# A change to a kernel

A Trainium2 kernel in raw Bass. Each change is traced through the code before it is run; then its result is given, and at the end why.

## The inputs

From the reference program:

~~~python
kernel_name = 'mk_recurrent_d2_jaxref_r8_6437e5'
~~~

The reference program's inputs, by name, type and shape:

~~~text
L0_attn_hidden_states: float32 [4, 1024, 256]
L0_attn_Wq: float32 [256, 256]
L0_attn_bq: float32 [256]
L0_attn_Wk: float32 [128, 256]
L0_attn_bk: float32 [128]
L0_attn_Wv: float32 [128, 256]
L0_attn_bv: float32 [128]
L0_attn_Wo: float32 [256, 256]
L0_attn_bo: float32 [256]
L0_attn_rand_matrix: float32 [8, 16]
L0_ffn_wg: float32 [8, 256]
L0_ffn_w1: float32 [8, 256, 352]
L0_ffn_w2: float32 [8, 176, 256]
L1_attn_Wq: float32 [256, 256]
L1_attn_bq: float32 [256]
L1_attn_Wk: float32 [256, 256]
L1_attn_bk: float32 [256]
L1_attn_Wv: float32 [256, 256]
L1_attn_bv: float32 [256]
L1_attn_Wo: float32 [256, 256]
L1_attn_bo: float32 [256]
L1_ffn_gate_w: float32 [16, 256]
L1_ffn_expert_gate_up: float32 [16, 352, 256]
L1_ffn_expert_down: float32 [16, 256, 176]
L1_ffn_shared_gate_up: float32 [1408, 256]
L1_ffn_shared_down: float32 [256, 704]
L1_ffn_shared_gate_vec: float32 [1, 256]
~~~

## The kernel

This version passes the check below. Parts that the changes do not touch are left out, as marked.

~~~python
from contextlib import ExitStack, contextmanager
import concourse.bass as bass
from concourse import mybir
F32 = mybir.dt.float32
F32R = mybir.dt.float32r
ALU = mybir.AluOpType
ACT = mybir.ActivationFunctionType
AX = mybir.AxisListType
P = 128
BATCH, SEQ, HID = 4, 1024, 256
TOKENS = BATCH * SEQ
TILES = TOKENS // P
KT = HID // P
CHUNK = 512
CHUNKS = TOKENS // CHUNK
TPC = CHUNK // P
HEADS, D = 16, 16
# ... lines 18 to 21 left out
POS_TILES = SEQ // P
EPS = 1e-5
NEG = -1e30
# ... lines 25 to 29 left out
RW1 = E1 + 2
# ... lines 31 to 41 left out
GH = 4
GROUPS = HEADS // GH
STRIP, VW = 32, D + 1
QK_TILES = 2 * HID // P
STACK = P - 2
APART = 4
ROUNDS = GROUPS * BATCH
LEFT0 = 20
SPAN = SEQ // CHUNK
RING0 = 18
LOADS = 5
SPARE = 2 * RING0 * HID + KT * W0
@contextmanager
def phase(nc, shared=None):
    if shared is not None:
        yield shared
        return
    with Scope() as ctx:
        ctx.callback(nc.all_engine_barrier, sem_only=True)
        ctx.callback(ctx.clear, nc)
        with nc.Block(no_gpsimd_drain=True) as block:
            yield ctx, block
# ... lines 64 to 74 left out
def new_semaphore(nc, ctx, name):
    handle = ctx.enter_context(nc.semaphore(name))
    ctx.numbers.append(handle.num)
    return handle
class Steps:
    def __init__(self, eng, sem):
        self.eng, self.sem, self.n, self.base = eng, sem, 0, 0
# ... lines 82 to 85 left out
def three_passes(pe, out, w_hi, w_lo, x_hi, x_lo, kt, first=True, last=True, check=False):
    n = 0
    for k in range(kt):
        for w, x in ((w_hi, x_hi), (w_hi, x_lo), (w_lo, x_hi)):
            ins = pe.matmul(out, w(k), x(k), start=first and n == 0, stop=last and n == 3 * kt - 1,
                            skip_group_check=check)
            n += 1
    return ins
# ... lines 94 to 101 left out
def split_weights(nc, tag, pairs, loads, scale=(), shared=None, blank=None, blanked=None):
# ... lines 103 to 105 left out
            def _(dve):
                dve.memset(blank.bitcast(F32), 0.0).then_inc(blanked, 1)
# ... lines 108 to 112 left out
        def _(sp):
            for dst, src in loads:
                sp.dma_start(dst, src).then_inc(w_in, 16)
        @block.vector
        def _(dve):
            dve.wait_ge(w_in, 16 * len(loads))
            for dst, src, factor in scale:
                dve.tensor_scalar(dst, src, factor, None, ALU.mult).then_inc(scaled, 1)
            if scale:
                dve.wait_ge(scaled, len(scale))
            for raw, hi, lo in pairs:
                dve.tensor_copy(hi, raw).then_inc(hi_done, 1)
            for n, (raw, hi, lo) in enumerate(pairs):
                dve.wait_ge(hi_done, n + 1)
                dve.tensor_tensor(lo, raw, hi.bitcast(F32), ALU.subtract).then_inc(lo_done, 1)
            if pairs:
                dve.wait_ge(lo_done, len(pairs))
# ... lines 130 to 134 left out
        for lag, stage in stages:
            if lag <= n < tiles + lag:
                stage(n - lag, (n - lag) % POS_TILES, (n - lag) // POS_TILES)
    whole = tiles // POS_TILES
# ... lines 139 to 166 left out
        def sb(name, shape, dt=F32):
            return ctx.enter_context(nc.sbuf_tensor(f"{tag}_{name}", shape, dt))
        def sem(name):
            return new_semaphore(nc, ctx, f"{tag}_{name}")
# ... lines 171 to 174 left out
        self.logits, self.tile_ids, self.pos, self.wts, self.te = logits, tile_ids, pos, wts, te
# ... lines 176 to 179 left out
        self.need, self.whole, self.more, self.ends, self.base = (sb(x, [P, E]) for x in ("need", "whole", "more", "ends", "base"))
# ... lines 181 to 185 left out
        self.steps, self.shifted, self.soft_done, self.cum_done, self.prefix_done, self.prefix_out, self.rank_done, self.slots_done = (
            sem(x) for x in ("steps", "shifted", "soft_done", "cum_done", "prefix_done", "prefix_out", "rank_done", "slots_done"))
# ... lines 188 to 200 left out
        logits, left, used, cum, same, rank, wts = self.logits, self.left, self.used, self.cum, self.same, self.rank, self.wts
        top, one, total, need, whole, more, ends, base = (self.top, self.one, self.total, self.need, self.whole, self.more, self.ends,
                                                          self.base)
# ... lines 204 to 314 left out
def first_attention(nc, a, x_v, x_sb, rows, mean_rstd, xs_dram, logits, w_raw, XT_hi, XT_lo, w_all, bias, cos, sin, rblk, ident,
                    before, every, tile_ids, o_dram, pos, wts, te, sent):
    NQ, NQK, NV = HEADS * D, QK_HEADS * D, KV_HEADS * D
    NVE = NV + E0
    BATCHED, GROUP, PAIR = 4, 4, 2
    BESIDE, RING = 3 * POS_TILES, RING0
    QUADS, PAIRS = TILES // GROUP, TILES // PAIR
    with phase(nc) as (ctx, block):
        def sem(name):
            return new_semaphore(nc, ctx, f"fa_{name}")
        def sb(name, shape, dt=F32):
# ... lines 326 to 332 stand in the diff
        turns, whole = (sb(x, [P, 2, QK_HEADS, RF]) for x in ("turns", "whole"))
        apart = sb("apart", [P, 2, HEADS, KV_HEADS, RF])
# ... lines 335 to 340 left out
        psT, psO = ps("psT", [P, CHUNK], 2), ps("psO", [P, CHUNK], 2)
        psQ, psV, psR, psP = (ps(x, [P, CHUNK], 1)[0] for x in ("psQ", "psV", "psR", "psP"))
# ... lines 343 to 391 left out
            sp.dma_start(tile_ids, a["tile_ids"].rearrange("(a n) -> a n", a=1)[:, 0:SLOTS1]).then_inc(ids_in, 16)
# ... lines 393 to 576 left out
        def _(pool):
            def rotate(t, i, b):
# ... lines 579 to 585 stand in the diff
                    sin_i = sin[:, i, half * RF:half * RF + RF].unsqueeze(1).broadcast_to([P, QK_HEADS, RF])
                    other = (1 - half) * RF
# ... lines 588 to 594 stand in the diff
            pool.wait_ge(trig_in, 32)
            for n in range(TILES + 2 * POS_TILES):
# ... lines 597 to 700 left out
        self.X, = spans(arena, (2, KT, CHUNK))
        self.w_raw, = spans(arena[:, self.RAW * WE:], (MIDS, WT))
# ... lines 703 to 705 left out
def project_beside_experts(nc, tag, o_tile, scale, s_keep, s_dram, w_dram, E, NT, te, w_hi, w_lo, xs_dram, ys_dram, ident, bufs,
# ... lines 707 to 709 left out
    FIRST = POS_TILES * -(-(E + LAG) // POS_TILES)
    def projected(n):
        return range(PAIR * n, PAIR * (n + 1)) if 0 <= n < E else ()
    with phase(nc) as (ctx, block):
        def sem(name):
            return new_semaphore(nc, ctx, f"{tag}_{name}")
        def sb(name, shape, dt=F32):
            return ctx.enter_context(nc.sbuf_tensor(f"{tag}_{name}", shape, dt))
        def ps(name):
            return [ctx.enter_context(nc.psum_tensor(f"{tag}_{name}{i}", [P, CHUNK], F32)) for i in range(2)]
# ... lines 720 to 726 left out
        psT, psU, psH, psY = ps("psT"), ps("psU"), ps("psH"), ps("psY")
        oT_done, oT_out, s_done, s_out, hiw_done, low_done = (
            sem(x) for x in ("oT_done", "oT_out", "s_done", "s_out", "hiw_done", "low_done"))
# ... lines 730 to 781 left out
            def _(pool):
                for j in range(LEFT0):
                    pool.wait_ge(oT_done, j * 4 // 3 + 1)
                    send(pool, pos, TOP0, rows, xs_dram, sent, TILES * TOP0 - LEFT0 + j)
# ... lines 786 to 904 left out
        def _(dve):
# ... lines 906 to 942 left out
            dve.wait_ge(bo_in, 16)
            in_steps(dve, (LAG, x_low), (LAG + 1, gated), (LAG + 2, h_low), tiles=NT, first=FIRST, beside=beside)
# ... lines 945 to 956 stand in the diff
        def sb(name, shape, dt=F32):
            return ctx.enter_context(nc.sbuf_tensor(f"gp_{name}", shape, dt))
        def ps(name, shape, n):
            return [ctx.enter_context(nc.psum_tensor(f"gp_{name}{i}", shape, F32)) for i in range(n)]
        y, c = sb("y", [P, R, TOP0, HID]), sb("c", [P, BUFS, HID])
        XT_hi, XT_lo = sb("XT_hi", [P, KT, RING, CHUNK], F32R), sb("XT_lo", [P, KT, RING, CHUNK], F32R)
# ... lines 963 to 969 stand in the diff
            sem(x) for x in ("first_done", "comb_done", "gate_done", "mul_done", "sum_done", "eps_done", "root_done", "rstd_done",
                             "xn_done", "xT_done", "hi_done", "lo_done", "v_done", "v_out", "logits_out", "pads_done", "qk_done",
                             "qkhi_out", "qklo_out", "xT_out"))
        x1_stored = [sem(f"x1_stored{i}") for i in range(KEPT)]
        saved = [sem(f"saved{i}") for i in range(RING)]
# ... lines 975 to 983 stand in the diff
        @block.gpsimd
# ... lines 985 to 990 stand in the diff
                gather(pool, y_dram, pos, y[:, t % R, :, :], t, TOP0, got[t % R])
            def product(t):
                pool.wait_ge(gate_done, t + 1)
                pool.tensor_tensor(s_sb[:, t, :], s_sb[:, t, :], c[:, t % BUFS, :], ALU.mult).then_inc(mul_done, 1)
            steps((0, rows), (2, product))
        @block.vector
        def _(dve):
            def combine(t):
# ... lines 999 to 1010 left out
            def inverse_root(t):
# ... lines 1012 to 1015 left out
            def normalise(t):
                dve.wait_ge(rstd_done, t // TPC + 1)
                dve.wait_ge(x1_stored[t % KEPT], 16 * (t // KEPT + 1))
                dve.tensor_scalar(x_sb[:, t, :], x_sb[:, t, :], mean_rstd[:, t, 0:1], mean_rstd[:, t, 1:2], ALU.subtract, ALU.mult)\
# ... lines 1020 to 1026 stand in the diff
                if t >= BUFS:
                    dve.wait_ge(v_stored[t % BUFS], t // BUFS * 16)
                dve.tensor_tensor(v_st[:, t % BUFS, :, 0:D], psV[t % 2][:, 0:HID].rearrange("p (h d) -> p h d", d=D),
                                  bias_v[:].rearrange("p (h d) -> p h d", d=D), ALU.add).then_inc(v_out, 1)
            def qk_low_half(k):
                m = k % BUFS
                dve.wait_ge(qkhi_out, k + 1)
                if k >= BUFS:
# ... lines 1035 to 1043 stand in the diff
                act.wait_ge(got[t % R], 16 * TOP0 * (t // R + 1))
                if t >= BUFS:
                    act.wait_ge(mul_done, t - BUFS + 1)
                act.activation(c[:, t % BUFS, :], y[:, t % R, 0, :], ACT.Copy, scale=wts[:, t, 0:1]).then_inc(first_done, 1)
# ... lines 1048 to 1059 left out
            def high_half(t):
                act.wait_ge(xT_done, t + 1)
                g = t // TPC
# ... lines 1063 to 1069 stand in the diff
                m = k % BUFS
                act.wait_ge(qk_done, k + 1)
                if k >= BUFS:
                    act.wait_ge(qk_stored[m], k // BUFS * 32)
                act.activation(qk_hi[:, m, :], psK[m][:], ACT.Identity, bias=bias_qk[:, m:m + 1]).then_inc(qkhi_out, 1)
            act.activation(first_slot[1].rearrange("p h (t n) -> p (h t) n", n=P), ident[:, :].unsqueeze(1).broadcast_to([P, GH * POS_TILES, P]),
                           ACT.Copy, scale=0.0).then_inc(zeroed, 1)
            steps((1, first), (2, gate), (4, root), (BASE, high_half), (BASE + 2, keep_logits),
                  (BASE + QK_LAG, qk_high_half))
        @block.tensor
        def _(pe):
# ... lines 1081 to 1087 left out
            def values_and_logits(t):
# ... lines 1089 to 1092 left out
                             lambda k: w_vr[0][:, k, :], lambda k: w_vr[1][:, k, :], KT).then_inc(v_done, 1)
            def features(k):
                g, m = divmod(k, QK_TILES)
                if m == 0:
                    pe.wait_ge(lo_done, (g + 1) * TPC)
                if k >= BUFS:
                    pe.wait_ge(qklo_out, k - (BUFS - 1))
# ... lines 1100 to 1106 stand in the diff
                sp.wait_ge(sum_done, t + 1)
                sp.dma_start(x1_dram[t], x_sb[:, t, :]).then_inc(x1_stored[t % KEPT], 16)
            def save(t):
# ... lines 1110 to 1113 left out
            def store_v(t):
                sp.wait_ge(v_out, t + 1)
                sp.dma_start(v_dram[t], v_st[:, t % BUFS, :, :].rearrange("p h c -> p (h c)")).then_inc(v_stored[t % BUFS], 16)
            def store_qk(k):
                (g, m), b = divmod(k, QK_TILES), k // POS_TILES
                side, rows = m // KT, slice(m % KT * P, m % KT * P + P)
                first = g % SPAN * CHUNK
                sp.wait_ge(qklo_out, k + 1)
# ... lines 1122 to 1133 stand in the diff
                sp.wait_ge(saved[i], 16 * len(range(i, CHUNKS, RING)))
            for b in range(BUFS):
                sp.wait_ge(v_stored[b], 16 * TILES // BUFS)
                sp.wait_ge(qk_stored[b], 32 * TILES // BUFS)
def shared_and_gate(nc, tag, w_dram, xt_dram, y_dram, pos, wts, got, sig, x_dram, s_dram, out_dram, early, shared=None):
    NM = MIDS
    with phase(nc, shared) as (ctx, block):
        def sem(name):
            return new_semaphore(nc, ctx, f"{tag}_{name}")
        def sb(name, shape, dt=F32):
            return ctx.enter_context(nc.sbuf_tensor(f"{tag}_{name}", shape, dt))
        R, raw, X = len(got), early.w_raw, early.X
# ... lines 1146 to 1152 left out
        psG, psU = ([ctx.enter_context(nc.psum_tensor(f"{tag}_{n}{i}", [P, CHUNK], F32)) for i in range(2)] for n in ("psG", "psU"))
        psY = [ctx.enter_context(nc.psum_tensor(f"{tag}_psY{i}", [P, TPC, HID], F32)) for i in range(2)]
# ... lines 1155 to 1194 left out
        def _(pool):
            def rows(m):
                t, k = divmod(m, TOP1)
                if t >= R and k == 0:
                    pool.wait_ge(part_done, (t - R + 1) * (TOP1 - 1))
                pool.indirect_dma_start(y[:, t % R, k, :], None, y_dram, bass.IndirectOffsetOnAxis(pos[:, t, k:k + 1], 0)).then_inc(got[t % R], 16)
            for n in range(N):
                for half, done in enumerate((up_done, lo_done)):
                    if n or half:
                        pool.wait_ge(done, n + half)
                    for m in range(2 * PACE * n + PACE * half, 2 * PACE * n + PACE * (half + 1)):
                        if m % 4 != 3 and m // 4 * 3 + m % 4 < TILES * TOP1:
                            rows(m // 4 * 3 + m % 4)
# ... lines 1208 to 1361 left out
def load_stacks(sp, qk_dram, n, QS, KS, loaded):
    rows = qk_dram[:, :, n, :, :].rearrange("c s (r h) n -> s r c (h n)", h=GH)
    for half in range(2):
# ... lines 1365 to 1371 stand in the diff
        def sem(name):
            return new_semaphore(nc, ctx, f"ca_{name}")
        def sb(name, shape, dt=F32):
            return ctx.enter_context(nc.sbuf_tensor(f"ca_{name}", shape, dt))
        QS, KS = ([x] for x in first_slot)
        VA = sb("VA", [P, SLOTS, POS_TILES, GH * VW])
        for i in range(1, SLOTS):
            QS.append(sb(f"QS{i}", [P, GH, SEQ], F32R))
# ... lines 1380 to 1399 stand in the diff
        OT = sb("OT", [P, CHUNK])
        rsum = sb("rsum", [P, TPC, GH])
        waited = sb("waited", [1, PTS + 1])
        masked_row = sb("masked_row", [P, 3, CHUNK])
        o_sb = sb("o_sb", [P, 2, TPC, GH, D])
        BANKS = 3
        psM = [ctx.enter_context(nc.psum_tensor(f"ca_psM{i}", [P, CHUNK], F32)) for i in range(BANKS)]
# ... lines 1407 to 1415 stand in the diff
        ao_stored = [sem("ao_stored0"), sem("ao_stored1")]
        routing = Routing(nc, ctx, "r1", logits, E1, TOP1, 0.0, SLOTS1, 5, tile_ids, pos, wts, te)
        PIECES, PREFIX = routing.PIECES, routing.PREFIX
        FRONT = PREFIX % NS + NS - WHOLE + 1
        PREFIXED, PREFIX_STEP = divmod(PREFIX - FRONT - 1, NS)
# ... lines 1421 to 1425 left out
            at = n * NS + s + FRONT
            return at if at < PIECES else None
# ... lines 1428 to 1437 stand in the diff
            def pull_values(n):
                sp.dma_start(VA[:, n % SLOTS, :, :], values[n // GROUPS, n % GROUPS]).then_inc(stack_in[n % SLOTS], 16)
            def pull(n):
                slot = n % SLOTS
                if n >= SLOTS:
                    sp.wait_ge(s_done, (n - SLOTS + 1) * (GH * NS))
                load_stacks(sp, qk_dram, n, QS[slot], KS[slot], stack_in[slot])
                if n >= SLOTS:
                    sp.wait_ge(pv_done, (n - SLOTS + 1) * NS)
                pull_values(n)
# ... lines 1448 to 1458 left out
            def load_early(n):
                for s in sent:
# ... lines 1461 to 1477 stand in the diff
                if n:
# ... lines 1479 to 1488 left out
        def _(pool):
# ... lines 1490 to 1493 left out
            def cuts(n):
                for s in range(NS):
                    off = steps[s][2]
                    pool.wait_ge(exp_done, n * (GH * NS) + GH * s + GH)
                    if s in cut_steps:
                        diagonal = PT[:, s % PTS, :, off:off + P]
                        pool.tensor_tensor(waited[:, s % PTS:s % PTS + 1], waited[:, PTS:], waited[:, PTS:], ALU.mult).then_inc(cut_done, 1)
                        pool.affine_select(out=diagonal, in_=diagonal, compare_op=ALU.is_ge, fill=0.0, base=0,
                                           pattern=[[0, GH], [1, P]], channel_multiplier=-1).then_inc(cut_done, 1)
# ... lines 1503 to 1510 left out
        @block.vector
        def _(dve):
# ... lines 1513 to 1520 stand in the diff
                    for h in range(nh):
                        ins = dve.tensor_tensor_reduce(masked_row[:, (n * NU + u) % BANKS, h * w:(h + 1) * w], bank[:, h * w:(h + 1) * w], mask_row[:, CHUNK - w:CHUNK], 1.0, NEG,
                                                       ALU.add, ALU.max, part[:, k0 // CHUNK, h0 + h, qt:qt + 1])
                    ins.then_inc(unit_out, 1)
                else:
# ... lines 1526 to 1532 stand in the diff
                dve.tensor_copy(maxima[:, :, 0:TPC], lower[:, :, 0:TPC]).then_inc(whole_done, 1)
                dve.tensor_tensor(maxima[:, :, TPC:], lower[:, :, TPC:], upper, ALU.max).then_inc(whole_done, 1)
            def negate(n):
                dve.wait_ge(mT_done, n + 1)
                if n:
                    slot_of_last(n)
                dve.tensor_scalar(m_f[:, :], psX[0:NR, 0:P], -1.0, None, ALU.mult).then_inc(m_neg, 1)
                dve.wait_ge(m_neg, n + 1)
                dve.tensor_copy(m_hi[:, :], m_f[:, :]).then_inc(mhi_done, 1)
                dve.wait_ge(mhi_done, n + 1)
                dve.tensor_tensor(m_lo[:, :], m_f[:, :], m_hi[:, :].bitcast(F32), ALU.subtract).then_inc(mlo_done, 1)
            def slot_of_last(n):
                dve.wait_ge(s_done, (n - 1) * (GH * NS) + 1)
            def divide(n, c):
# ... lines 1547 to 1549 left out
                dve.wait_ge(sum_done, n * SPAN + c + 1)
                if n:
                    dve.wait_ge(ao_stored[c], n * 16)
# ... lines 1553 to 1559 stand in the diff
                    divide(n - 1, 1)
                if s == USE[0]:
# ... lines 1562 to 1566 left out
                for k in todo[1:]:
                    unit(*k)
# ... lines 1569 to 1583 stand in the diff
            divide(ROUNDS - 1, 1)
        @block.scalar
        def _(act):
            def collect(n, c):
                act.wait_ge(pv_done, n * NS + last_step[c] + 1)
                if n or c:
                    act.wait_ge(oT_done, n * SPAN + c)
                act.activation(OT[:, :], psO[:, :], ACT.Copy).then_inc(ot_out, 1)
            def exps(n):
                for s, (c, kt, off) in enumerate(steps):
                    if n * NS + s >= PTS:
                        act.wait_ge(pv_done, n * NS + s - (PTS - 1))
                    for h in range(GH):
                        act.wait_ge(s_done, n * (GH * NS) + GH * s + h + 1)
                        act.activation(PT[:, s % PTS, h, off:CHUNK], psS[(GH * s + h) % BANKS][:, off:CHUNK], ACT.Exp)\
                           .then_inc(exp_done, 1)
                        if h == 1 and s == COPY[1] and n:
# ... lines 1601 to 1606 stand in the diff
                exps(n)
            collect(ROUNDS - 1, 1)
        @block.tensor
        def _(pe):
# ... lines 1611 to 1618 stand in the diff
                ins.then_inc(unit_done, 1)
            def transpose_maxima(n):
                pe.wait_ge(whole_done, n * 2 + 2)
# ... lines 1622 to 1646 left out
            def transpose_out(n, c):
# ... lines 1648 to 1652 left out
                else:
                    pe.wait_ge(o_out, n * SPAN)
                for q in range(TPC):
# ... lines 1656 to 1662 stand in the diff
                        unit(*todo[h])
                for k in todo[GH:]:
# ... lines 1665 to 1669 left out
                if n == PREFIXED and s == PREFIX_STEP:
                    pe.wait_ge(o_out, n * SPAN)
                    routing.sum_prefixes(pe, psX, before, every)
                if s == WHOLE and n + 1 < ROUNDS:
# ... lines 1674 to 1691 stand in the diff
            for s in range(NS - LAG, NS):
                values(ROUNDS - 1, s)
            transpose_out(ROUNDS - 1, 1)
def build(nc, a, out):
# ... lines 1696 to 1701 left out
    qk_dram = dram("qk_scratch", [2, 2, ROUNDS, GH * D, SEQ])
    v_dram = dram("v_scratch", [TILES, P, HEADS * VW])
    m_dram = dram("m_scratch", [2, GH * POS_TILES, P])
    ao_dram = dram("ao_scratch", [ROUNDS, POS_TILES, P, GH * D])
    x1_dram = dram("x1_scratch", [TILES, P, HID])
    xt_dram = dram("xt_scratch", [CHUNKS, P, KT, CHUNK])
# ... lines 1708 to 1712 left out
    with Scope() as top:
        top.callback(top.clear, nc)
        def sb(ctx, name, shape, dt=F32):
            return ctx.enter_context(nc.sbuf_tensor(name, shape, dt))
        ident = sb(top, "ident", [P, P])
        pos = [sb(top, f"pos{n}", [P, TILES, k], mybir.dt.uint32) for n, k in enumerate((TOP0, TOP1))]
        wts = [sb(top, f"wts{n}", [P, TILES, k]) for n, k in enumerate((TOP0, TOP1))]
        te = [sb(top, f"te{n}", [1, s], mybir.dt.int32) for n, s in enumerate((SLOTS0, SLOTS1))]
# ... lines 1721 to 1724 left out
        got = [[new_semaphore(nc, top, f"got{n}_{i}") for i in range(4 + 4 * n)] for n in range(2)]
        first_in = new_semaphore(nc, top, "first_in")
        with ExitStack() as held:
            mean_rstd = sb(held, "mean_rstd", [P, TILES, 2])
# ... lines 1729 to 1734 stand in the diff
                s0 = sb(first, "s0", [P, TILES, HID])
                xn = s0
                with ExitStack() as c3:
                        w_raw = sb(c3, "wqkvr0_raw", [P, KT, W0])
                        XT_hi, XT_lo, w_high = spans(spare[:, :], (RING0, HID), (RING0, HID), (KT, W0))
# ... lines 1740 to 1761 left out
                b_raw, bias_qk, bias_v = (sb(first, "b_raw", [P, QK_TILES]), sb(first, "bias_qk", [P, QK_TILES]),
                                          sb(first, "bias_v", [P, HID]))
                with phase(nc) as middle:
                    zeroed = new_semaphore(nc, middle[0], "gp_zeroed")
                    split_weights(nc, "w1", [(w_raw[:, :, 0:2 * HID], wqk[0][:], wqk[1][:]),
                                             (w_raw[:, :, 2 * HID:], wvr[0][:], wvr[1][:])],
                                  [(w_raw[:], a["wqkvr1"]), (b_raw[:], a["bias_qk1"]),
                                   (bias_v[:], a["bias_v1"].partition_broadcast(P))],
                                  scale=[(w_raw[:, :, 0:HID], w_raw[:, :, 0:HID], 0.25), (bias_qk[:, 0:KT], b_raw[:, 0:KT], 0.25),
# ... lines 1771 to 1780 stand in the diff
            w_hi, w_lo = sb(c, "ffn1_hi", [P, E1, WE], F32R), sb(c, "ffn1_lo", [P, E1, WE], F32R)
            def load_shared(sp):
                for g in range(2):
                    for k in range(KT):
                        sp.dma_start(early.X[:, g, k, :], xt_dram[g, :, k]).then_inc(early.xt_in[g][k], 16)
                for w in range(early.WB):
                    sp.dma_start(early.w_raw[:, w, :], a["shared1"][w]).then_inc(early.w_in[w], 16)
# ... lines 1788 to 1805 stand in the diff
    from concourse.bass_utils import run_bass_kernel_spmd
    w = {k: np.asarray(v) for k, v in inputs.items()}
# ... lines 1808 to 1818 left out
        both = np.concatenate([gate[:, last:], up[:, last:]], 1)
# ... lines 1820 to 1841 left out
    a["tile_ids"] = np.arange(SLOTS1, dtype=np.float32)
# ... lines 1843 to 1859 left out
~~~

## The check

Each version is built for the chip and then run in the instruction-level simulator with its race detector on. The run must end, and the outputs must be finite and agree with the reference within bounds. A version can fail by a data race, a semaphore race, a deadlock, NaN or inf, wrong values, a read of memory that it has not written, or a refusal by the build. The simulator fills memory that was never written with NaN and refuses most reads of bytes that still belong to an earlier tile.

## Change 1, to the kernel above

~~~diff
--- before.py
+++ after.py
@@ -326,7 +326,8 @@
             return ctx.enter_context(nc.sbuf_tensor(f"fa_{name}", shape, dt))
         def ps(name, shape, n):
             return [ctx.enter_context(nc.psum_tensor(f"fa_{name}{i}", shape, F32)) for i in range(n)]
-        qk, rot_a, rot_b, rot, sq, rotT = (sb(x, [P, 2, NQK]) for x in ("qk", "rot_a", "rot_b", "rot", "sq", "rotT"))
+        qk, rot, sq, rotT = (sb(x, [P, 2, NQK]) for x in ("qk", "rot", "sq", "rotT"))
+        rot_a, rot_b = sb("rot_a", [P, NQK]), sb("rot_b", [P, NQK])
         v = sb("v", [P, TILES, NV])
         n2, inv = sb("n2", [P, POS_TILES, QK_HEADS]), sb("inv", [P, POS_TILES, QK_HEADS])
         p_sb = sb("p_sb", [P, POS_TILES, QK_HEADS, RF])
@@ -579,7 +580,9 @@
                 pool.wait_ge(qk_out, t + 1)
                 if late(t, 2):
                     pool.wait_ge(rotT_done, t - 1)
-                q3, a3, b3 = (x[:, i % 2, :].rearrange("p (h d) -> p h d", d=D) for x in (qk, rot_a, rot_b))
+                if t >= 1:
+                    pool.wait_ge(rot_done, t)
+                q3, a3, b3 = (x.rearrange("p (h d) -> p h d", d=D) for x in (qk[:, i % 2, :], rot_a[:, :], rot_b[:, :]))
                 cos_i = cos[:, i, :].unsqueeze(1).broadcast_to([P, QK_HEADS, D])
                 pool.tensor_tensor(a3, q3, cos_i, ALU.mult).then_inc(rot_parts, 1)
                 for half in range(2):
@@ -588,7 +591,7 @@
                     pool.tensor_tensor(b3[:, :, half * RF:half * RF + RF], q3[:, :, other:other + RF], sin_i, ALU.mult)\
                         .then_inc(rot_parts, 1)
                 pool.wait_ge(rot_parts, t * 3 + 3)
-                pool.tensor_tensor(rot[:, i % 2, :], rot_a[:, i % 2, :], rot_b[:, i % 2, :], ALU.add).then_inc(rot_done, 1)
+                pool.tensor_tensor(rot[:, i % 2, :], rot_a[:, :], rot_b[:, :], ALU.add).then_inc(rot_done, 1)
             pool.memset(ones[:].bitcast(F32), 1.0).then_inc(ones_done, 1)
             pool.memset(blank[:, :], 0.0).then_inc(ones_done, 1)
             routing.ranks(pool)
@@ -945,12 +948,21 @@
 def gather(pool, y_dram, pos, dst, tile, TOP, got):
     for k in range(TOP):
         pool.indirect_dma_start(dst[:, k, :], None, y_dram, bass.IndirectOffsetOnAxis(pos[:, tile, k:k + 1], 0)).then_inc(got, 16)
+MAXIMA_UNITS = [(qt, k0, w, h0, min(CHUNK // w, GH)) for qt in range(POS_TILES)
+                for k0, w in [(k, min(CHUNK, (qt + 1) * P - k)) for k in range(0, (qt + 1) * P, CHUNK)]
+                for h0 in range(0, GH, min(CHUNK // w, GH))]
 def gate_and_project(nc, y_dram, pos, wts, got, x_sb, s_sb, x1_dram, mean_rstd, logits, w_qk, w_vr, bias_qk, bias_v, ident,
-                     qk_dram, v_dram, xt_dram, first_slot, first_in, zeroed, shared=None):
+                     qk_dram, v_dram, xt_dram, first_slot, first_in, zeroed, mask_row, masked_row, part, shared=None):
     BUFS, RING, KEPT = 4, 3, 8
     R, BASE, QK_LAG = len(got), 8, 5
     assert BUFS == TPC == QK_TILES and R == BUFS
-    NV = HID + RW1
+    NV, NU = HID + RW1, len(MAXIMA_UNITS)
+    FETCH, UNITS_AT, LAST = BASE + QK_LAG + 1 + SPAN * QK_TILES + 1, 27, TILES + BASE + QK_LAG
+    assert FETCH < UNITS_AT
+    def units_of(n):
+        wide = 2 * (LAST - UNITS_AT)
+        halves = [range(NU * k // wide, NU * (k + 1) // wide) for k in (2 * (n - UNITS_AT), 2 * (n - UNITS_AT) + 1)]
+        return halves if UNITS_AT <= n < LAST else [(), ()]
     with phase(nc, shared) as (ctx, block):
         def sem(name):
             return new_semaphore(nc, ctx, f"gp_{name}")
@@ -963,7 +975,9 @@
         XT = sb("XT", [P, KT, RING, CHUNK])
         v_st = sb("v_st", [P, BUFS, HEADS, VW])
         qk_hi, qk_lo = sb("qk_hi", [P, BUFS, CHUNK], F32R), sb("qk_lo", [P, BUFS, CHUNK], F32R)
-        psT, psV, psK = ps("psT", [P, HID], 2), ps("psV", [P, CHUNK], 2), ps("psK", [P, CHUNK], BUFS)
+        psT, psV, psK = ps("psT", [P, 2, HID], 1), ps("psV", [P, CHUNK], 2), ps("psK", [P, CHUNK], BUFS)
+        psT, (psM,) = [psT[0][:, i, :] for i in range(2)], ps("psM", [P, CHUNK], 1)
+        unit_done, unit_out, mask_blank, mask_done = (sem(x) for x in ("unit_done", "unit_out", "mask_blank", "mask_done"))
         count, aggr_step = tile_statistics(nc, ctx, "ln1", x_sb, mean_rstd)
         (first_done, comb_done, gate_done, mul_done, sum_done, eps_done, root_done, rstd_done, xn_done, xT_done, hi_done, lo_done,
          v_done, v_out, logits_out, pads_done, qk_done, qkhi_out, qklo_out, xT_out) = (
@@ -975,9 +989,11 @@
         v_stored = [sem(f"v_stored{i}") for i in range(BUFS)]
         qk_stored = [sem(f"qk_stored{i}") for i in range(BUFS)]
         def steps(*stages):
-            for n in range(TILES + max(lag for lag, _ in stages)):
+            for n in range(TILES + max(lag for lag, _ in stages if lag is not None)):
                 for lag, stage in stages:
-                    if lag <= n < TILES + lag:
+                    if lag is None:
+                        stage(n)
+                    elif lag <= n < TILES + lag:
                         stage(n - lag)
         def columns(XT, t, k=slice(None)):
             return XT[:, k, t // TPC % RING, t % TPC * P:t % TPC * P + P]
@@ -985,6 +1001,11 @@
         def _(pool):
             for b in range(BUFS):
                 pool.memset(v_st[:, b, :, D:VW], 1.0).then_inc(pads_done, 1)
+            pool.memset(mask_row[:, :], 0.0).then_inc(mask_blank, 1)
+            pool.wait_ge(mask_blank, 1)
+            diagonal = mask_row[:, CHUNK - P:CHUNK]
+            pool.affine_select(out=diagonal, in_=diagonal, compare_op=ALU.is_ge, fill=NEG, base=0,
+                               pattern=[[-1, P]], channel_multiplier=1).then_inc(mask_done, 1)
             def rows(t):
                 if t >= R:
                     pool.wait_ge(comb_done, t - R + 1)
@@ -1020,7 +1041,7 @@
                    .then_inc(xn_done, 1)
             def low_half(t):
                 dve.wait_ge(hi_done, t + 1)
-                dve.tensor_tensor(columns(XT_lo, t), psT[t % 2][:].rearrange("p (k n) -> p k n", k=KT),
+                dve.tensor_tensor(columns(XT_lo, t), psT[t % 2].rearrange("p (k n) -> p k n", k=KT),
                                   columns(XT_hi, t).bitcast(F32), ALU.subtract).then_inc(lo_done, 1)
             def values(t):
                 dve.wait_ge(v_done, t + 1)
@@ -1035,9 +1056,28 @@
                     dve.wait_ge(qk_stored[m], k // BUFS * 32)
                 dve.scalar_tensor_tensor(qk_lo[:, m, :], psK[m][:], bias_qk[:, m:m + 1], qk_hi[:, m, :].bitcast(F32),
                                          ALU.add, ALU.subtract).then_inc(qklo_out, 1)
+            def unit(u):
+                qt, k0, w, h0, nh = MAXIMA_UNITS[u]
+                dve.wait_ge(unit_done, u + 1)
+                if k0 + w == (qt + 1) * P:
+                    for h in range(nh):
+                        ins = dve.tensor_tensor_reduce(masked_row[:, h * w:(h + 1) * w], psM[:, h * w:(h + 1) * w], mask_row[:, CHUNK - w:CHUNK],
+                                                       1.0, NEG, ALU.add, ALU.max, part[:, k0 // CHUNK, h0 + h, qt:qt + 1])
+                else:
+                    ins = dve.tensor_reduce(part[:, k0 // CHUNK, h0:h0 + nh, qt], psM[:, 0:nh * w].rearrange("p (h k) -> p h k", h=nh), AX.X,
+                                            ALU.max)
+                ins.then_inc(unit_out, 1)
+            def units_before(n):
+                if n == UNITS_AT:
+                    dve.wait_ge(mask_done, 1)
+                for u in units_of(n - 1)[1]:
+                    unit(u)
+            def units_behind(n):
+                for u in units_of(n)[0]:
+                    unit(u)
             dve.wait_ge(pads_done, BUFS)
-            steps((5, inverse_root), (BASE, normalise), (BASE + 1, low_half), (1, combine), (BASE + 2, values), (3, residual),
-                  (BASE + QK_LAG + 1, qk_low_half))
+            steps((5, inverse_root), (BASE, normalise), (BASE + 1, low_half), (None, units_before), (1, combine), (BASE + 2, values),
+                  (3, residual), (None, units_behind), (BASE + QK_LAG + 1, qk_low_half))
         @block.scalar
         def _(act):
             def first(t):
@@ -1063,7 +1103,7 @@
                 if g >= RING and t % TPC == 0:
                     act.wait_ge(qk_done, (g - RING + 1) * QK_TILES)
                     act.wait_ge(saved[g % RING], 16 * (g // RING))
-                act.activation(columns(XT, t), psT[t % 2][:].rearrange("p (k n) -> p k n", k=KT), ACT.Copy).then_inc(xT_out, 1)
+                act.activation(columns(XT, t), psT[t % 2].rearrange("p (k n) -> p k n", k=KT), ACT.Copy).then_inc(xT_out, 1)
                 act.wait_ge(xT_out, t + 1)
                 act.activation(columns(XT_hi, t), columns(XT, t), ACT.Copy).then_inc(hi_done, 1)
             def qk_high_half(k):
@@ -1100,7 +1140,23 @@
                 three_passes(pe, psK[m][:], lambda j: w_qk[0][:, j, m * P:(m + 1) * P],
                              lambda j: w_qk[1][:, j, m * P:(m + 1) * P], lambda j: XT_hi[:, j, g % RING, :],
                              lambda j: XT_lo[:, j, g % RING, :], KT).then_inc(qk_done, 1)
-            steps((BASE, transpose), (BASE + 1, values_and_logits), (BASE + QK_LAG, features))
+            def unit(u):
+                qt, k0, w, h0, nh = MAXIMA_UNITS[u]
+                if u == 0:
+                    pe.wait_ge(first_in, 16 * (LOADS - 1))
+                else:
+                    pe.wait_ge(unit_out, u)
+                for h in range(nh):
+                    ins = pe.matmul(psM[:, h * w:(h + 1) * w], first_slot[0][0:STACK, h0 + h, qt * P:(qt + 1) * P],
+                                    first_slot[1][0:STACK, h0 + h, k0:k0 + w], start=True, stop=True, skip_group_check=True)
+                ins.then_inc(unit_done, 1)
+            def units_before(n):
+                for u in units_of(n)[0]:
+                    unit(u)
+            def units_behind(n):
+                for u in units_of(n)[1]:
+                    unit(u)
+            steps((BASE, transpose), (BASE + 1, values_and_logits), (None, units_before), (BASE + QK_LAG, features), (None, units_behind))
         @block.sync
         def _(sp):
             def keep(t):
@@ -1122,12 +1178,13 @@
                 for half, st in enumerate((qk_hi, qk_lo)):
                     dst = qk_dram[half, side].rearrange("(b g) r n -> b (g r) n", g=GROUPS)[b, rows, first:first + CHUNK]
                     sp.dma_start(dst, st[:, m, :].bitcast(F32)).then_inc(qk_stored[m], 16)
-            steps((3, keep), (BASE + 2, save), (BASE + 2, store_v), (BASE + QK_LAG + 1, store_qk))
-            sp.wait_ge(zeroed, 2)
-            for m in range(QK_TILES):
-                sp.wait_ge(qk_stored[m], 32 * SPAN)
-                sp.wait_ge(v_stored[m], 16 * POS_TILES // BUFS)
-            load_stacks(sp, qk_dram, 0, first_slot[0], first_slot[1], first_in)
+            def fetch(n):
+                if n == FETCH:
+                    sp.wait_ge(zeroed, 2)
+                    for m in range(QK_TILES):
+                        sp.wait_ge(qk_stored[m], 32 * SPAN)
+                    load_stacks(sp, qk_dram, 0, first_slot[0], first_slot[1], first_in)
+            steps((3, keep), (BASE + 2, save), (BASE + 2, store_v), (BASE + QK_LAG + 1, store_qk), (None, fetch))
             for i in range(KEPT):
                 sp.wait_ge(x1_stored[i], 16 * TILES // KEPT)
             for i in range(RING):
@@ -1365,7 +1422,7 @@
         sp.dma_start(QS[half:P:APART, :, :].rearrange("p h n -> p (h n)").bitcast(F32),
                      rows[0, :, half:half + 1, :].broadcast_to([D, 2, GH * SEQ])).then_inc(loaded, 16)
         sp.dma_start(KS[half:P:APART, :, :].rearrange("p h n -> p (h n)").bitcast(F32), rows[1]).then_inc(loaded, 16)
-def causal_attention(nc, qk_dram, v_dram, ident, mask_row, m_dram, ao_dram, logits, before, every, tile_ids, pos, wts, te,
+def causal_attention(nc, qk_dram, v_dram, ident, mask_row, part, m_dram, ao_dram, logits, before, every, tile_ids, pos, wts, te,
                      sig, rows, xs_dram, sent, early, o_tile, wo_dram, bo_dram, w_dram, first_slot, first_in):
     SLOTS, PTS, LAG = 3, 3, 2
     with phase(nc) as (ctx, block):
@@ -1380,20 +1437,22 @@
             KS.append(sb(f"KS{i}", [P, GH, SEQ], F32R))
         one_rows = sb("one_rows", [2, P])
         PT = sb("PT", [P, PTS, GH, CHUNK])
-        units = [(qt, k0, w, h0, min(CHUNK // w, GH)) for qt in range(POS_TILES)
-                 for k0, w in [(k, min(CHUNK, (qt + 1) * P - k)) for k in range(0, (qt + 1) * P, CHUNK)]
-                 for h0 in range(0, GH, min(CHUNK // w, GH))]
+        units = MAXIMA_UNITS
         NU = len(units)
         steps = [(c, kt, max(kt * P - c * CHUNK, 0)) for c in range(SPAN) for kt in range((c + 1) * TPC)]
         NS = len(steps)
         cut_steps = [s for s, (c, kt, _) in enumerate(steps) if kt * P >= c * CHUNK]
-        WHOLE, FIRST = 7, NU * 7 // 16
+        WHOLE, FIRST, FIRST_STEP = 7, NU * 7 // 16, 2
         ahead = [list(range(FIRST + (NU - FIRST) * s // WHOLE, FIRST + (NU - FIRST) * (s + 1) // WHOLE)) if s < WHOLE else
                  list(range(FIRST * (s - WHOLE) // (NS - WHOLE), FIRST * (s - WHOLE + 1) // (NS - WHOLE))) for s in range(NS)]
         assert NS * GH % SLOTS == 0 and NS % PTS == 0
+        ahead_first = [list(range(NU * max(s - FIRST_STEP, 0) // (WHOLE - FIRST_STEP), NU * max(s + 1 - FIRST_STEP, 0) // (WHOLE - FIRST_STEP)))
+                       for s in range(WHOLE)] + ahead[WHOLE:]
+        def units_ahead(n, s):
+            later = n + 1 + s // WHOLE
+            return [(later, u) for u in (ahead if n else ahead_first)[s]] if later < ROUNDS else []
         COPY, TURN, USE = (WHOLE - 1, 2), (WHOLE + 2, 3), (WHOLE + 3, 4)
         last_step = [max(s for s, (c, _, _) in enumerate(steps) if c == cc) for cc in range(SPAN)]
-        part = sb("part", [P, SPAN, GH, POS_TILES])
         maxima = sb("maxima", [P, GH, POS_TILES])
         NR = GH * POS_TILES
         m_f, m_hi, m_lo = sb("m_f", [NR, P]), sb("m_hi", [NR, P], F32R), sb("m_lo", [NR, P], F32R)
@@ -1407,9 +1466,9 @@
         psS = [ctx.enter_context(nc.psum_tensor(f"ca_psS{i}", [P, CHUNK], F32)) for i in range(BANKS)]
         psO = ctx.enter_context(nc.psum_tensor("ca_psO", [P, CHUNK], F32))
         psX = ctx.enter_context(nc.psum_tensor("ca_psX", [P, CHUNK], F32))
-        (ones_done, zeros_done, filled, unit_done, unit_out, whole_done, mT_done, m_neg, mhi_done, mlo_done, s_done, exp_done, cut_done, pv_done,
+        (ones_done, zeros_done, keys_zeroed, filled, unit_done, unit_out, whole_done, mT_done, m_neg, mhi_done, mlo_done, s_done, exp_done, cut_done, pv_done,
          ot_out, oT_done, sum_done, o_out, m_kept, blank_done) = (sem(x) for x in (
-             "ones_done", "zeros_done", "filled", "unit_done", "unit_out", "whole_done", "mT_done", "m_neg", "mhi_done", "mlo_done",
+             "ones_done", "zeros_done", "keys_zeroed", "filled", "unit_done", "unit_out", "whole_done", "mT_done", "m_neg", "mhi_done", "mlo_done",
              "s_done", "exp_done", "cut_done", "pv_done", "ot_out", "oT_done", "sum_done", "o_out", "m_kept", "blank_done"))
         stack_in = [first_in] + [sem(f"stack_in{i}") for i in range(1, SLOTS)]
         m_in = [sem(f"m_in{i}") for i in range(SLOTS)]
@@ -1428,10 +1487,8 @@
         @block.gpsimd
         def _(pool):
             pool.memset(one_rows[:, :], 1.0).then_inc(filled, 1)
+            pool.memset(QS[1][:, :, :].bitcast(F32), 0.0).then_inc(zeros_done, 1)
             routing.ranks(pool)
-            for stack in (QS, KS):
-                pool.memset(stack[1][:, :, :].bitcast(F32), 0.0).then_inc(zeros_done, 1)
-        masked = masks(nc, mask_row, (ctx, block))
         @block.sync
         def _(sp):
             values = v_dram.rearrange("(b t) p (g c) -> b g p t c", t=POS_TILES, g=GROUPS)
@@ -1461,17 +1518,19 @@
                     sp.wait_ge(s, 16 * TILES * TOP1 // len(sent))
                 sp.wait_ge(ao_stored[0], 16 * n)
                 early.load(sp, o_tile, wo_dram, bo_dram, w_dram)
-            for n in range(SLOTS):
-                if n:
-                    sp.wait_ge(zeros_done, 2 * n)
-                if 1 <= n < SLOTS - 1:
-                    pull(n)
-                if n == 0:
-                    pull_values(n)
-                    sp.wait_ge(filled, 1)
+            def one_key_rows(n):
                 sp.dma_start(KS[n][STACK:P, :, :].rearrange("r h (c n) -> r (h c) n", n=P).bitcast(F32),
                              one_rows[:, :].unsqueeze(1).broadcast_to([2, GH * POS_TILES, P])).then_inc(ones_done, 16)
+            sp.wait_ge(filled, 1)
+            one_key_rows(0)
             maxima_rows(0, 0)
+            pull_values(0)
+            sp.wait_ge(zeros_done, 1)
+            sp.wait_ge(keys_zeroed, 1)
+            pull(1)
+            one_key_rows(1)
+            sp.wait_ge(zeros_done, 3)
+            one_key_rows(2)
             for n in range(ROUNDS):
                 if n + SLOTS - 1 < ROUNDS:
                     pull(n + SLOTS - 1)
@@ -1513,8 +1572,8 @@
             route = routing.pieces(dve, psX)
             def unit(n, u):
                 qt, k0, w, h0, nh = units[u]
-                dve.wait_ge(unit_done, n * NU + u + 1)
-                if u == 0 and n:
+                dve.wait_ge(unit_done, (n - 1) * NU + u + 1)
+                if u == 0:
                     dve.wait_ge(whole_done, n * 2)
                 bank = psM[(n * NU + u) % BANKS]
                 if k0 + w == (qt + 1) * P:
@@ -1526,7 +1585,8 @@
                     dve.tensor_reduce(part[:, k0 // CHUNK, h0:h0 + nh, qt], bank[:, 0:nh * w].rearrange("p (h k) -> p h k", h=nh), AX.X,
                                       ALU.max).then_inc(unit_out, 1)
             def whole(n):
-                dve.wait_ge(unit_out, n * NU + NU)
+                if n:
+                    dve.wait_ge(unit_out, n * NU)
                 lower, upper = part[:, 0, :, :], part[:, 1, :, TPC:]
                 if n:
                     dve.wait_ge(mT_done, n)
@@ -1553,7 +1613,7 @@
                 dve.tensor_tensor(o_sb[:, c, :, :, :], o4[:, :, :, 0:D], rsum[:, :, :].unsqueeze(3).broadcast_to([P, TPC, GH, D]),
                                   ALU.mult).then_inc(o_out, 1)
             def step(n, s):
-                todo = [(n + 1 + s // WHOLE, u) for u in ahead[s] if n + 1 + s // WHOLE < ROUNDS]
+                todo = units_ahead(n, s)
                 for k in todo[:1]:
                     unit(*k)
                 if s == USE[1] and n:
@@ -1569,15 +1629,10 @@
                 if s == WHOLE - 1 and n + 1 < ROUNDS:
                     whole(n + 1)
             dve.memset(psO[:, :], 0.0).then_inc(blank_done, 1)
+            whole(0)
+            negate(0)
             for at in range(FRONT):
                 route(at)
-            dve.wait_ge(masked, 1)
-            for u in range(NU):
-                unit(0, u)
-            whole(0)
-            negate(0)
-            for u in range(FIRST):
-                unit(1, u)
             for n in range(ROUNDS):
                 for s in range(NS):
                     step(n, s)
@@ -1601,6 +1656,8 @@
                             collect(n - 1, 1)
                         if h == 1 and s == COPY[0]:
                             collect(n, 0)
+            act.activation(KS[1][:, :, :].rearrange("p h (t n) -> p (h t) n", n=P), ident[:, :].unsqueeze(1).broadcast_to([P, GH * POS_TILES, P]),
+                           ACT.Copy, scale=0.0).then_inc(keys_zeroed, 1)
             act.activation(sig, logits[:, :, E1], ACT.Sigmoid).then_inc(gate_done, 1)
             routing.exponentials(act)
             for n in range(ROUNDS):
@@ -1611,8 +1668,8 @@
             def unit(n, u):
                 (qt, k0, w, h0, nh), slot = units[u], n % SLOTS
                 bank = psM[(n * NU + u) % BANKS]
-                if n * NU + u >= BANKS:
-                    pe.wait_ge(unit_out, n * NU + u - (BANKS - 1))
+                if (n - 1) * NU + u >= BANKS:
+                    pe.wait_ge(unit_out, (n - 1) * NU + u - (BANKS - 1))
                 for h in range(nh):
                     ins = pe.matmul(bank[:, h * w:(h + 1) * w], QS[slot][0:STACK, h0 + h, qt * P:(qt + 1) * P],
                                     KS[slot][0:STACK, h0 + h, k0:k0 + w], start=True, stop=True, skip_group_check=True)
@@ -1656,7 +1713,7 @@
                     ins = pe.transpose(psX[:, q * P:(q + 1) * P], OT[:, q * P:(q + 1) * P], ident[:, :])
                 ins.then_inc(oT_done, 1)
             def step(n, s):
-                todo = [(n + 1 + s // WHOLE, u) for u in ahead[s] if n + 1 + s // WHOLE < ROUNDS]
+                todo = units_ahead(n, s)
                 for h in range(GH):
                     scores(n, s, h)
                     if h < len(todo):
@@ -1674,18 +1731,17 @@
                     transpose_maxima(n + 1)
                 if n * NS + s >= LAG:
                     values(*divmod(n * NS + s - LAG, NS))
-            pe.wait_ge(stack_in[0], 16 * LOADS)
-            for u in range(NU):
-                unit(0, u)
             transpose_maxima(0)
-            pe.wait_ge(stack_in[1], 16 * LOADS)
-            for u in range(FIRST):
-                unit(1, u)
-            pe.wait_ge(ones_done, 16 * SLOTS)
+            pe.wait_ge(ones_done, 16)
             pe.wait_ge(blank_done, 1)
             for n in range(ROUNDS):
                 pe.wait_ge(m_in[n % SLOTS], (n // SLOTS + 1) * 16)
+                if n == 1:
+                    pe.wait_ge(ones_done, 16 * SLOTS)
                 for s in range(NS):
+                    if n == 0 and s == FIRST_STEP:
+                        pe.wait_ge(stack_in[0], 16 * LOADS)
+                        pe.wait_ge(stack_in[1], 16 * LOADS)
                     if s == WHOLE and n + 2 < ROUNDS:
                         pe.wait_ge(stack_in[(n + 2) % SLOTS], ((n + 2) // SLOTS + 1) * (16 * LOADS))
                     step(n, s)
@@ -1729,6 +1785,7 @@
             logits = sb(held, "logits", [P, TILES, RW1])
             spare = sb(held, "spare", [P, SPARE], F32R)
             first_slot = list(spans(spare[:, :], (GH, SEQ), (GH, SEQ)))
+            mask_row, part = sb(held, "mask_row", [P, CHUNK]), sb(held, "part", [P, SPAN, GH, POS_TILES])
             before, every = sb(held, "before", [P, P]), sb(held, "every", [P, P])
             tile_ids = sb(held, "tile_ids", [1, SLOTS1])
             with ExitStack() as first:
@@ -1771,10 +1828,10 @@
                                          (bias_qk[:, KT:QK_TILES], b_raw[:, KT:QK_TILES], 1.0)], shared=middle,
                                   blank=first_slot[0], blanked=zeroed)
                     gate_and_project(nc, ys_dram[0], pos[0], wts[0], got[0], x_sb, s0, x1_dram, mean_rstd, logits, wqk, wvr, bias_qk,
-                                     bias_v, ident, qk_dram, v_dram, xt_dram, first_slot, first_in, zeroed, middle)
+                                     bias_v, ident, qk_dram, v_dram, xt_dram, first_slot, first_in, zeroed, mask_row,
+                                     w_raw[:, 0, 0:CHUNK], part, middle)
             with ExitStack() as c:
-                mask_row = sb(c, "mask_row", [P, CHUNK])
-                causal_attention(nc, qk_dram, v_dram, ident, mask_row, m_dram, ao_dram, logits, before[:], every[:],
+                causal_attention(nc, qk_dram, v_dram, ident, mask_row, part, m_dram, ao_dram, logits, before[:], every[:],
                                  tile_ids[:, 0:SLOTS1], pos[1], wts[1], te[1][:, :], sig[:, :], x_sb, xs_dram[1], sent[1], early,
                                  o_tile, a["wo1"], a["bo1"], a["ffn1"], first_slot, first_in)
         with ExitStack() as c:
@@ -1788,18 +1845,6 @@
             project_beside_experts(nc, "f1", o_tile, 1.0, None, s1_dram, a["ffn1"], E1, SLOTS1, te[1], w_hi, w_lo, xs_dram[1], ys_dram[1],
                                    ident, early, load_last=load_shared)
         shared_and_gate(nc, "g1", a["shared1"], xt_dram, ys_dram[1], pos[1], wts[1], got[1], sig, x1_dram, s1_dram, out_v, early)
-def masks(nc, mask_row, shared=None):
-    with phase(nc, shared) as (ctx, block):
-        filled = new_semaphore(nc, ctx, "mk_filled")
-        done = new_semaphore(nc, ctx, "mk_done")
-        @block.gpsimd
-        def _(pool):
-            pool.memset(mask_row[:, :], 0.0).then_inc(filled, 1)
-            pool.wait_ge(filled, 1)
-            diagonal = mask_row[:, CHUNK - P:CHUNK]
-            pool.affine_select(out=diagonal, in_=diagonal, compare_op=ALU.is_ge, fill=NEG, base=0,
-                               pattern=[[-1, P]], channel_multiplier=1).then_inc(done, 1)
-    return done
 def kernel(**inputs):
     import numpy as np
     import concourse.bacc as bacc
~~~

### Trace

1. Hunks in order.
- `rot_a`, `rot_b` lose a buffer dimension, and a `rot_done` wait is added.
- `MAXIMA_UNITS` moves to module level. `gate_and_project` takes `mask_row, masked_row, part` and defines `units_of`.
- `psT` becomes one 2 KiB tensor with two halves, and `psM` is added with four semaphores.
- `steps` accepts a lag of `None`. Pool builds the mask, and DVE and PE gain units.
- SP fetches round 0's stacks at `n == FETCH`.
- Attention: units of round 0 are gone, unit counts shift by NU, `keys_zeroed` is new, SP's startup is unrolled, and PE waits `ones_done` 16 and later 48.
- `mask_row` and `part` move to `held`; `masks` is removed.

2. Rotation. At t=1 Pool waits `rot_done` 1, so the add of t=0 has finished reading `rot_a`, `rot_b` before they are rewritten. At t=31 it waits 31. Each add increments once, and the increment comes earlier in the same queue, so the single buffers are safe.

3. Unit lists. Per qt 0..7 the units number 1, 2, 4, 4, 5, 6, 8, 8, so NU=38. LAST=32+8+5=45, and steps 27..44 give 36 halves of one or two units. PE's last step is 44 (largest lag 13) and DVE's is 45 (largest lag 14). DVE's `units_of(n - 1)[1]` at 45 takes the last half, so both engines run u=0..37 in order.

4. Can PE and DVE block each other? At n=27 PE does transpose(19), values(18), the first half, features(14), the second half. A second unit in a half waits on DVE's previous one. DVE's `units_behind(27)` follows combine(26), values(17) and residual(24); the first needs ACT's `first(26)`, which stands before ACT's `qk_high_half(14)`, and values(17) needs PE's step 26. The second half is drained by DVE's `units_before(28)`, behind low_half(19), which needs transpose(19), already issued. No cycle appears in printed lines, in the middle or at 44/45.

5. Fetch. FETCH=8+5+1+8+1=23. Batch 0 needs k=0..7, the last stored at n=21. The wait is `qk_stored[m]` >= 64, while k=8 and k=9 have also been issued. Can k=8 fill the count for m=0? `qk_low_half(8)` first waits `k // BUFS * 32` = 64, and store 8 waits `qklo_out` 9, so 64 is complete before that third pair starts. No mix. `zeroed` 2 comes from the two blanking writes. Four loads give `first_in` 64, which PE's u=0 awaits; the values load, bringing 80, is issued after the phase barrier.

6. Unit data. PE awaits `unit_out` u before rewriting `psM`. The same chain orders DVE's rewrite of the single `masked_row`: unit u, `unit_out`, PE, `unit_done`, unit u+1. `masked_row` is `w_raw[:, 0, 0:CHUNK]`, whose readers on DVE finish at `dve.wait_ge(lo_done, len(pairs))`. `mask_row` is complete by `mask_done`. `part[:,0]` is covered for qt 0..7 and `part[:,1]` for qt 4..7, which is exactly what `whole` reads. Stack rows 0..125 are zeroed or loaded.

7. `psT`. The halves now share one bank. Can transpose(t) write one half while the other is read? DVE's `normalise(t)` stands before `low_half(t-1)`, and PE's preceding values step concerns t-2, so the printed order does not hold transpose(t) behind the reads of t-1. ACT's `high_half(t-1)` or DVE's `low_half(t-1)` may then be reading the same bank and quadrants. The Trainium skill's PSUM page says that TensorE writing a bank while ScalarE or VectorE reads it collides even at disjoint columns. The transpose's own waits (lines 1081 to 1087) are left out, so this remains a possibility and not a proof. The bytes themselves are disjoint.

8. Attention counts. Round 1, u=0 is unit index 0: DVE waits `unit_done` 1 and `whole_done` 2, and `whole(0)` increments twice. `whole(1)` waits 38. PE at index 3 waits `unit_out` 1; banks keep cycling by 38+u modulo 3. `transpose_maxima(0)` waits `whole_done` 2, and DVE reaches `whole(0)` after one memset, so the start does not block. The removed `masked` wait is covered by DVE's own wait for `mask_done` in `gate_and_project`.

9. Zeros. `pull(1)` follows `zeros_done` 1 (QS[1]) and `keys_zeroed` 1 (KS[1]). Slot 2 waits `zeros_done` 3, one below the old 4, matching the one memset moved to ACT; the slot 2 increments stand in left-out lines.

10. `ones_done`. Formerly PE waited only `16 * SLOTS` = 48, the total of all three DMAs. Now it executes `pe.wait_ge(ones_done, 16)` for slot 0 alone. SP issues `one_key_rows(0)`, `maxima_rows(0, 0)`, `pull_values(0)`, two zero waits, `pull(1)`, `one_key_rows(1)`, the wait for 3, `one_key_rows(2)`. Every one of these writes has `.then_inc(ones_done, 16)` on the same semaphore. Does anything complete DMA 0 before DMA 1 is issued? No printed SP line waits `ones_done`. The zero waits belong to Pool and ACT, and the maxima chain passes through PE's `transpose_maxima(0)`, which precedes PE's wait. Nothing printed makes SP depend on PE having passed 16.

11. Could queue order close it? The Trainium skill's DMA page says completion is not FIFO per issuing engine, that HWDGE posts 16 − k increments at once, and that two DMAs in flight on one semaphore let a wait pass before the earlier has landed. The destination has two partitions, so k is at most 2: the sequencer posts at least 14 of each DMA's 16 at once. Slot 0's scores need the rows of ones in KS[0]'s rows 126 and 127. Thus different increments can meet the wait for 16. The later wait for 48 is a total and is sound.

12. Remaining places. PE takes `stack_in[0]` 80 and `stack_in[1]` 80 at step 2 of round 0; `ahead_first` is empty for steps 0 and 1, so no unit reads slot 1 sooner, and later steps cover all 38 units by step 6. Step 0 reads slot 0's stack, whose four loads were awaited in the earlier phase. Values first run at step LAG=2, after the 80.

13. Weighing. The shared `psT` bank comes earlier in time but depends on unseen transpose waits and touches disjoint bytes. The shared `ones_done` count has, in the printed lines, no edge ordering DMA 1's increments after the wait or after DMA 0's increments. The forecast is a semaphore race on `ones_done` at 16; a bank conflict on `psT` is the second candidate.

Verdict before the run: it fails with a semaphore race (chance of passing: 27 in 100).

### Result

The version failed with a data race.

~~~text
PsumBankConflict: PSUM bank conflict (core 0): PE WRITE(gp_psT0) and the earlier Activation READ(gp_psT0) both use PSUM bank 0, partitions 0-31, and nothing orders them: the earlier instruction is Activation instruction #638 and engine PE is only synchronized with Activation instructions through #636.
Prior Instruction I-10884 : ACT Activation wait:S[gp_xT_done]>=1 out=[dt.float32@gp_XT_set:[[3072, 128], [1536, 2], [1, 128]]] in=[dt.float32@gp_psT0_set:[[512, 128], [1, 256]], 0, 1, 0] func=ActivationFunctionType.Copy  update:S[gp_xT_out]++1
Current Instruction I-11351 :  PE Matmult wait:S[gp_xn_done]>=2 out=[dt.float32@gp_psT0_set+256:[[512, 128], [1, 128]]] in=[dt.float32@ident_set:[[128, 128], [1, 128]], dt.float32@x_sb_set+256:[[8192, 128], [1, 128]]] start_tensor_calc=True stop_tensor_calc=True is_transpose=True tile_size=(128, 128) tile_position=(0, 0) 
~~~

## Trying a fix

Step 7 found it: the PE write at `gp_psT0_set+256`, waiting `gp_xn_done` 2, is `transpose(1)`; the Activation read at offset 0, waiting `gp_xT_done` 1, is `high_half(0)`. PE needs `lo_done` t before `transpose(t)`. Steps 10 and 11's `ones_done` fault is mended too.

~~~diff
--- before.py
+++ after.py
@@ -1157,5 +1157,9 @@
                 for u in units_of(n)[1]:
                     unit(u)
-            steps((BASE, transpose), (BASE + 1, values_and_logits), (None, units_before), (BASE + QK_LAG, features), (None, units_behind))
+            def bank_read(t):
+                if t:
+                    pe.wait_ge(lo_done, t)
+            steps((BASE, bank_read), (BASE, transpose), (BASE + 1, values_and_logits), (None, units_before), (BASE + QK_LAG, features),
+                  (None, units_behind))
         @block.sync
         def _(sp):
@@ -1528,4 +1532,5 @@
             sp.wait_ge(zeros_done, 1)
             sp.wait_ge(keys_zeroed, 1)
+            sp.wait_ge(ones_done, 16)
             pull(1)
             one_key_rows(1)
~~~

`low_half(t - 1)` follows `hi_done` t, so `lo_done` t covers both readers of the bank before `transpose(t)`. Its DVE step follows `normalise(t)` and needs only PE's earlier steps, so no cycle appears. The SP wait finishes the first `ones_done` DMA before the second is issued and depends only on that DMA. The risk left is a fault in left-out lines that the bank conflict hid; a pass is more likely than not. Chance of passing: 77 in 100.

The patched version passed the check.

The run confirms that the two waits together pass the check; neither was tested alone, and the version was not run on a chip. The patch cures both faults and keeps the change. It gives up overlap between PE's transpose of one tile and the reads of the previous one, which a shared bank requires. The wait before `pull(1)` orders slightly more than needed: before `one_key_rows(1)` would do. The printed code shows no further place to mend.

## Why change 1 failed

The Trainium skill's PSUM page decides the case: a TensorE write and a ScalarE read of one bank and quadrant collide even at disjoint columns. On a chip an overlap raises `PSUM_COLLISION` and can return wrong data. Before the change, `ps("psT", [P, HID], 2)` gave alternate tiles two tensors. That they lay in different banks is inferred: that version passed, and the change leaves the transpose's lines as they were.

For `ones_done`, an increment that a wait did not count is safe only when it is ordered after the wait or after the counted increments. In the printed lines the later DMAs had neither order.

The trace in hindsight. Step 7 found the real pair, then filed it as "a possibility and not a proof"; step 13 put it second because it "depends on unseen transpose waits and touches disjoint bytes". Disjoint bytes are no defence under the page that step 7 itself cites. The diff leaves the transpose untouched, so its waits still belonged to two alternating buffers. DVE's printed order, with `normalise(t)` ahead of `low_half(t - 1)`, lets the transpose's input be ready early. That should have ranked this fault first, as it also lies in the earlier phase.

Steps 10 and 11 named a second fault, `pe.wait_ge(ones_done, 16)` with three DMAs on one semaphore. The first run stopped before reaching it, so no run showed it by itself. The reasoning that different increments can meet the wait for 16 agrees with the settled rule, and the patched version closes it with SP's own wait for 16. Recounting the 38 units, 36 halves and FETCH 23 finds no error.

To carry over. When PSUM buffers are merged into one bank, recheck every two accesses, reads or writes, that different engines make to the same quadrant of it: waits written for separate banks need not order them, and disjoint columns do not help.
